# Finer pipelining of the last expert tile and of the closing combine, normalise and store phase

A Trainium2 kernel in raw Bass, reviewed for correctness before it was run.

## The reference

~~~python
import numpy as np
import jax
import jax.numpy as jnp
def _softmax(x, axis=-1):
    return jax.nn.softmax(x, axis=axis)
def _gelu(x):
    return jax.nn.gelu(x, approximate=True)
def _silu(x):
    return jax.nn.silu(x)
def _sigmoid(x):
    return jax.nn.sigmoid(x)
def _layernorm(x, axis=-1, eps=1e-05):
    m = jnp.mean(x, axis=axis, keepdims=True)
    v = jnp.var(x, axis=axis, keepdims=True)
    return (x - m) / jnp.sqrt(v + eps)
def _scatter_add(tgt, idx, src, axis=0):
    return tgt.at[idx].add(src)
def _segment_sum(src, seg, n):
    return jax.ops.segment_sum(src, seg, n)
kernel_name = 'mk_sandwich_d1_jaxref_r8_7156fe'
def setup_inputs(seed: int=0):
    np.random.seed(seed)
    _w = jnp.asarray
    def _L0_attn_setup():
        import jax, jax.numpy as jnp
        import numpy as np
        N_EMBD = 128
        N_HEAD = 16
        HEAD_SIZE = 64
        LN_EPS = 0.001
        key = jax.random.key(seed)
        ks = jax.random.split(key, 7)
        B, S, D, H, E = (4, 256, N_EMBD, N_HEAD, HEAD_SIZE)
        x = jax.random.normal(ks[0], (B, S, D), dtype=jnp.float32)
        scale = 1.0 / np.sqrt(D)
        Wq = jax.random.normal(ks[1], (H, D, E), dtype=jnp.float32) * scale
        Wk = jax.random.normal(ks[2], (H, D, E), dtype=jnp.float32) * scale
        Wv = jax.random.normal(ks[3], (H, D, E), dtype=jnp.float32) * scale
        Wo = jax.random.normal(ks[4], (H * E, D), dtype=jnp.float32) * scale
        gamma = jnp.ones((D,), dtype=jnp.float32)
        beta = jnp.zeros((D,), dtype=jnp.float32)
        return {'x': x, 'Wq': Wq, 'Wk': Wk, 'Wv': Wv, 'Wo': Wo, 'gamma': gamma, 'beta': beta}
    _L0_attn_in = _L0_attn_setup()
    def _L0_ffn_setup():
        import jax, jax.numpy as jnp
        import numpy as np
        S, B, H, F, E, K = (256, 4, 128, 512, 8, 2)
        key = jax.random.key(seed)
        k1, k2, k3, k4 = jax.random.split(key, 4)
        scale_h = 1.0 / np.sqrt(H)
        scale_f = 1.0 / np.sqrt(F)
        return {'x': jax.random.normal(k1, (S, B, H), dtype=jnp.float32), 'router_w': jax.random.normal(k2, (H, E), dtype=jnp.float32) * scale_h, 'w1': jax.random.normal(k3, (E, H, F), dtype=jnp.float32) * scale_h, 'w2': jax.random.normal(k4, (E, F, H), dtype=jnp.float32) * scale_f}
    _L0_ffn_in = _L0_ffn_setup()
    _d = {'L0_attn_x': _L0_attn_in['x'], 'L0_attn_Wq': _L0_attn_in['Wq'], 'L0_attn_Wk': _L0_attn_in['Wk'], 'L0_attn_Wv': _L0_attn_in['Wv'], 'L0_attn_Wo': _L0_attn_in['Wo'], 'L0_attn_gamma': _L0_attn_in['gamma'], 'L0_attn_beta': _L0_attn_in['beta'], 'L0_ffn_router_w': _L0_ffn_in['router_w'], 'L0_ffn_w1': _L0_ffn_in['w1'], 'L0_ffn_w2': _L0_ffn_in['w2']}
    _x0 = _d['L0_attn_x']
    _d['L0_attn_x'] = jax.random.normal(jax.random.fold_in(jax.random.key(seed), 1), (16, 256, 128), dtype=_x0.dtype)
    del _x0
    return _d
def reference(L0_attn_x, L0_attn_Wq, L0_attn_Wk, L0_attn_Wv, L0_attn_Wo, L0_attn_gamma, L0_attn_beta, L0_ffn_router_w, L0_ffn_w1, L0_ffn_w2):
    def _L0_attn_ref(x, Wq, Wk, Wv, Wo, gamma, beta):
        import jax, jax.numpy as jnp
        import numpy as np
        N_EMBD = 128
        N_HEAD = 16
        HEAD_SIZE = 64
        LN_EPS = 0.001
        B, S, D = x.shape
        H, _, E = Wq.shape
        q = jnp.einsum('bsd,hde->bhse', x, Wq)
        k = jnp.einsum('bsd,hde->bhse', x, Wk)
        v = jnp.einsum('bsd,hde->bhse', x, Wv)
        scores = jnp.einsum('bhse,bhte->bhst', q, k)
        causal = jnp.tril(jnp.ones((S, S), dtype=bool))
        scores = jnp.where(causal, scores / jnp.sqrt(jnp.float32(E)), jnp.float32(-jnp.inf))
        attn = jax.nn.softmax(scores, axis=-1)
        out = jnp.einsum('bhst,bhte->bhse', attn, v)
        heads = out.transpose(0, 2, 1, 3).reshape(B, S, H * E)
        y = x + heads @ Wo
        mu = jnp.mean(y, axis=-1, keepdims=True)
        var = jnp.mean(jnp.square(y - mu), axis=-1, keepdims=True)
        y = (y - mu) * jax.lax.rsqrt(var + LN_EPS) * gamma + beta
        return y
    def _L0_ffn_ref(x, router_w, w1, w2):
        import jax, jax.numpy as jnp
        import numpy as np
        S, B, H, F, E, K = (256, 4, 128, 512, 8, 2)
        s, b, h = x.shape
        xt = x.reshape(-1, h)
        logits = xt @ router_w
        probs = jax.nn.softmax(logits, axis=-1)
        top_p, top_i = jax.lax.top_k(probs, K)
        out = jnp.zeros_like(xt)
        for e in range(E):
            gate_e = jnp.sum(jnp.where(top_i == e, top_p, 0.0), axis=-1)
            hidden = jax.nn.gelu(xt @ w1[e], approximate=True)
            out = out + gate_e[:, None] * (hidden @ w2[e])
        return out.reshape(s, b, h)
    x = L0_attn_x
    x = x + _layernorm(_L0_attn_ref(_layernorm(x, axis=-1), L0_attn_Wq, L0_attn_Wk, L0_attn_Wv, L0_attn_Wo, L0_attn_gamma, L0_attn_beta), axis=-1)
    x = x + _layernorm(_L0_ffn_ref(_layernorm(x, axis=-1), L0_ffn_router_w, L0_ffn_w1, L0_ffn_w2), axis=-1)
    return x
_drawn_inputs = setup_inputs
def setup_inputs(seed=0):
    import zlib
    import numpy as np
    out = dict(_drawn_inputs(seed))
    spreads = {'L0_attn_gamma': (1.0, 0.2), 'L0_attn_beta': (0.0, 0.1)}
    factors = {}
    for name, (base, spread) in spreads.items():
        noise = np.random.default_rng([zlib.crc32(name.encode()), seed]).standard_normal(out[name].shape)
        drawn = base * np.exp(spread * noise) if base else spread * noise
        out[name] = jnp.asarray(drawn.astype(out[name].dtype))
    for name, factor in factors.items():
        out[name] = (out[name] * factor).astype(out[name].dtype)
    return out
~~~

## The kernel before

This version passed the check below.

Parts that the change does not touch are left out, as marked.

~~~python
from contextlib import ExitStack
import concourse.bass as bass
from concourse import mybir
ALU = mybir.AluOpType
ACT = mybir.ActivationFunctionType
F32 = mybir.dt.float32
F32R = mybir.dt.float32r
BF16 = mybir.dt.bfloat16
U32 = mybir.dt.uint32
I32 = mybir.dt.int32
AX_X = mybir.AxisListType.X
P = 128
LN_EPS = 1e-5
ATT_EPS = 1e-3
MASKED = -3.0e38
def sandwich_kernel(nc, x, wq, wk, wv, wo, gamma, beta, router_w, w1, w2, out):
    B, S, D = x.shape
    H, _, E = wq.shape
    NE, _, F = w1.shape
    T = S // P
    NP = H // 2
    NF = F // P
    NT = B * T
    GT = 4
    NG = NT // GT
    N = NT * P
    K = 2
    ROWS = 2 * P
    CAP = N + ROWS
    TILES = K * N // ROWS + NE - 1
    RING = 8
    EARLY = 2 * RING
    LATE = TILES - EARLY
    LOOP_END = TILES // RING * RING
    KNOWN = B - 4
    assert EARLY * ROWS <= K * T * KNOWN * P - NE * (ROWS - 1)
    REC = D + 4
    C_ID, C_GATE = D, D + 1
    UNUSED = TILES - K * N // ROWS
    assert (D, E, T, NP, F) == (P, P // 2, 2, 8, 512) and NT % GT == 0
    x_tiles = x.rearrange("b (p t) d -> b p t d", p=P)
    sent = nc.dram_tensor("sent_rows", ((NE + 1) * CAP, REC), F32, kind="Internal").ap()
    back = nc.dram_tensor("expert_rows", (K * N + (NE + UNUSED) * ROWS, D), F32, kind="Internal").ap()
    back_groups = back[0:K * N, :].rearrange("(g p r k) d -> g p r k d", g=NG, p=P, r=K)
    out_groups = out.rearrange("(g b) (p t) d -> g p b t d", g=NG, p=P)
    with ExitStack() as ctx:
        def sb(name, shape, dt=F32):
            return ctx.enter_context(nc.sbuf_tensor(name, shape, dt))
        def bank(name):
            return ctx.enter_context(nc.psum_tensor(name, [P, 512], F32))
        sems = {}
        def sem(name):
            if name not in sems:
                sems[name] = ctx.enter_context(nc.semaphore(name))
# ... lines 55 to 125 left out
        pad_rec = sb("pad_rec", [P, NE, 2, REC])
        tile_no = sb("tile_no", [1, TILES])
        ones_row = sb("ones_row", [1, NE])
        cnt_f = sb("cnt_f", [1, NE])
# ... lines 130 to 139 left out
        tile_e = sb("tile_e", [1, LATE])
        tile_s = sb("tile_s", [1, LATE])
        tile_r = sb("tile_r", [1, LATE])
        expert_of = sb("expert_of", [1, TILES + RING], I32)
        row_of = sb("row_of", [1, TILES], I32)
        pad_row = sb("pad_row", [1, NE], I32)
        got = sb("got", [P, RING, 2, REC])
        gT = wv_hi[:].rearrange("p (s i r) -> p s i r", s=2, i=2)
        w1_e = wqk_hi[:].rearrange("p i c -> p (i c)").rearrange("p (s i f) -> p s i f", s=2, i=2)
        hidT = sb("hidT", [P, 2, NF, ROWS])
        yo = v_sb[:].rearrange("p t c -> p (t c)")[:, 0:RING * ROWS].rearrange("p (k t d) -> p k t d", k=RING, t=2)
        zz = w1_in[:].rearrange("p e f -> p (e f)").rearrange("p (s r k d) -> p s r k d", s=4, r=K, k=GT)
        zn = hidT[:, 0].rearrange("p c r -> p (c r)").rearrange("p (s k d) -> p s k d", s=2, k=GT)
        y_out = sb("y_out", [P, 2, GT, D])
        PARTS = [(g, 0, GT) for g in range(NG - 1)] + [(NG - 1, 0, GT // 2), (NG - 1, GT // 2, GT // 2)]
        NPART = len(PARTS)
        SC = [ctx.enter_context(nc.psum_tensor(f"SC{n}", [P, 2, 512], F32)) for n in range(2)]
        PT0, PT1O, M, A = (bank(n) for n in ("PT0", "PT1O", "M", "A"))
        O = PT1O[:, S:2 * S]
        LATE_Q, EARLY_Q = slice(0, S), slice(S, S + P)
        qk_mm, qk_sb = sem("qk_mm"), sem("qk_sb")
        s_mm = sem("s_mm")
        mx = sem("mx")
        exp_done = sem("exp_done")
        rc, nrm = sem("rc"), sem("nrm")
        t0_mm, t1_mm = sem("t0_mm"), sem("t1_mm")
        pt0_sb, pt1_sb = sem("pt0_sb"), sem("pt1_sb")
        pv_mm, o_sb = sem("pv_mm"), sem("o_sb")
        got_ld = [sem(f"got_ld{k}") for k in range(RING)]
        back_st = [sem(f"back_st{k}") for k in range(RING)]
        zz_ld = [sem(f"zz_ld{k}") for k in range(4)]
        out_st = [sem(f"out_st{k}") for k in range(2)]
        v_mm, v_done = sem("v_mm"), sem("v_done")
        wq_ld = [sem(f"wq_ld{g}") for g in range(2)]
        wk_ld = [sem(f"wk_ld{g}") for g in range(2)]
        w1_in_f, w1_hi_f, w1_lo_f = (w[:].rearrange("p e f -> p (e f)") for w in (w1_in, w1_hi, w1_lo))
        W1_BATCHES = 2
        W1_SLICE = NE * F // (NP * W1_BATCHES)
        block = ctx.enter_context(nc.Block())
        out_bank, rows_bank = M[:, 0:2 * D], PT0[:, 0:ROWS]
        sum_bank = (SC[0][:, 0], SC[0][:, 1], SC[1][:, 0], SC[1][:, 1])
        def before_out(attending):
            first = T * D if attending else T * D + 2 * T * NE
            return A[:, first:first + (T + 1) * NE]
        def logits_out(attending):
            first = T * D + (T + 1) * NE if attending else T * D
            return A[:, first:first + T * NE]
        LAG = 2
        def over_batches(body):
            for b in range(B):
                body(b)
        def half_cols(g):
            return slice(g * H * E // 2, (g + 1) * H * E // 2)
        def there(b, back=0):
            return not isinstance(b, int) or 0 <= b - back < B
        STEPS = NP // 2
        def v_turn(b, u):
            if u == STEPS - 1:
                return (0, 0, 4 * b + 5) if there(b, -1) else None
            return ((1, 0, 4 * b + 2), (0, 1, 4 * b + 3), (1, 1, 4 * b + 4))[u]
        def is_last(b):
            return isinstance(b, int) and b == B - 1
        def at(b, n, size):
            return slice(b * n, b * n + size) if isinstance(b, int) else bass.ds(b * n, size)
        @block.sync
        def _(sp):
            sp.dma_start(x_in[:], x_tiles[0]).then_inc(sem("x_in_ld"), 16)
            def load_qk(g):
                hs = slice(8 * g, 8 * g + 8)
                for i, (src, loaded) in enumerate(((wq, wq_ld[g]), (wk, wk_ld[g]))):
                    sp.dma_start(wqk_in[:, i, half_cols(g)].rearrange("p (h e) -> p h e", h=8),
                                 src[hs].rearrange("h d e -> d h e")).then_inc(loaded, 16)
# ... lines 212 to 236 left out
            def batch(b):
# ... lines 238 to 240 left out
                if there(b, 1):
                    if there(b, 2):
                        sp.wait_ge(sem("x1_done"), b - 1)
                    sp.dma_start(x_res[:], x_tiles[b - 1]).then_inc(sem("x_res_ld"), 16)
                if isinstance(b, int) and b < 2:
                    expert_weights(b)
            def table_values(row, largest, why):
# ... lines 248 to 250 left out
            def load_tiles(it, n=RING):
                rows = table_values(row_of[0:1, at(it, RING, n)], NE * CAP + (UNUSED - 1) * ROWS,
                                    "a tile's rows are in its expert's region or the unused tiles' after the last")
                for k in range(n):
                    if not (isinstance(it, int) and it == 0):
                        sp.wait_ge(back_st[k], 32 * it)
                    sp.dma_start(got[:, k], sent[bass.ds(rows[k], ROWS), :].rearrange("(t p) c -> p t c", p=P))\
                        .then_inc(got_ld[k], 16)
            def pads():
# ... lines 260 to 271 left out
            for it in range(1, EARLY // RING):
                load_tiles(it)
            pads()
            sp.wait_ge(sem("sent_st"), 16 * K * NT)
            sp.wait_ge(sem("pad_st"), 16 * NE)
            sp.wait_ge(sem("spare_st"), 16 * UNUSED)
            sp.wait_ge(sem("table_ok"), 1)
            with sp.Fori(EARLY // RING, TILES // RING) as it:
                load_tiles(it)
            load_tiles(TILES // RING, TILES - LOOP_END)
            for k in range(RING):
                sp.wait_ge(back_st[k], 32 * (TILES // RING + (k < TILES - LOOP_END)))
            def load_results(g):
                sp.dma_start(zz[:, g % 4], back_groups[g]).then_inc(zz_ld[g % 4], 16)
            for g in range(4):
                load_results(g)
            for n in range(NPART + 2):
                if n + 4 < NG:
                    sp.wait_ge(sem("z_sum"), n + 1)
                    load_results(n + 4)
                if n >= 2:
                    g, first, size = PARTS[n - 2]
                    sp.wait_ge(sem("y_out_done"), n - 1)
                    sp.dma_start(out_groups[g][:, first // T:(first + size) // T],
                                 y_out[:, n % 2, 0:size].rearrange("p (b t) d -> p b t d", t=T)).then_inc(out_st[n % 2], 16)
            for k in range(2):
                sp.wait_ge(out_st[k], 16 * len(PARTS[k::2]))
        @block.tensor
        def _(pe):
            mm = nc.tensor.matmul
            def x_transpose(b):
                pe.wait_ge(sem("xn_done"), b + 1)
                for t in range(T):
                    last = nc.tensor.transpose(M[:, t * P:(t + 1) * P], xn[b % 2][:, t, :], ident[:])
                last.then_inc(sem("xt_mm"), 1)
            def keep_busy(dst, n):
                for _ in range(n):
                    mm(dst[:, 0:S], ident_bf[:], mask[:].rearrange("p n t -> p (n t)"), start=True, stop=True,
                       skip_group_check=True)
            pe.wait_ge(sem("ident_ok"), 1)
            pe.wait_ge(sem("mask_ok"), 1)
            keep_busy(PT0, 13)
            x_transpose(0)
            keep_busy(PT0, 6)
            def product3(dst, a_hi, a_lo, b_hi, b_lo, start=True):
                mm(dst, a_hi, b_hi, start=start, stop=False, skip_group_check=True)
                mm(dst, a_hi, b_lo, start=False, stop=False, skip_group_check=True)
                return mm(dst, a_lo, b_hi, start=False, stop=True, skip_group_check=True)
            def qk_proj(c, dst=M, at_start=False):
                cs = slice(c * P, (c + 1) * P)
# ... lines 322 to 331 left out
            def scores(par):
                heads = [(k, slice(k * E, (k + 1) * E)) for k in range(2)]
                for k, r in heads:
                    mm(SC[par][:, k, LATE_Q], qk[r, par, 0, P:S], qk[r, par, 1, :], start=True, stop=False,
                       skip_group_check=True)
                for k, r in heads:
                    mm(SC[par][:, k, EARLY_Q], qk[r, par, 0, 0:P], qk[r, par, 1, 0:P], start=False, stop=False,
                       skip_group_check=True)
            def masks(par):
                for k in range(2):
                    last = mm(SC[par][:, k, P:S + P], ident_bf[:], mask[:].rearrange("p n t -> p (n t)"),
                              start=False, stop=True, skip_group_check=True)
                last.then_inc(s_mm, 1)
# ... lines 345 to 395 left out
            def step(b, u):
# ... lines 397 to 459 left out
                if k >= 1:
                    pe.wait_ge(pt0_sb, p)
                    pe.wait_ge(pt1_sb, p)
                    pe.wait_ge(v_done, 4 * b if u == 0 else 4 * b + 2 if u < 3 else 4 * b + 4)
                    pv_two((c - 2) % NP)
                if u == 1 and there(b, -1):
# ... lines 466 to 522 left out
            def rows_before(r, dst, fresh):
# ... lines 524 to 527 left out
                for g, terms in groups:
                    for n, (lhs, t) in enumerate(terms):
                        last = mm(dst[:, g * NE:(g + 1) * NE], lhs[:], sel_bf[:, t, :],
                                  start=(fresh and g == 0), stop=(n == len(terms) - 1), skip_group_check=True)
                last.then_inc(sem("before_mm"), 1)
            w2f = w2_sb[:].rearrange("p e c d -> p (e c d)")
            assert F == NF * D
            def experts(first, n):
                return list(nc.values_load_multi_w_load_instructions(
# ... lines 537 to 539 left out
            def rows_T(n, k, it, dst):
                pe.wait_ge(got_ld[k], 16 * (it + 1))
                if not (isinstance(n, int) and n < 2):
                    pe.wait_ge(sem("g_split"), n)
                for t in range(2):
                    last = nc.tensor.transpose(dst[:, t * P:(t + 1) * P], got[:, k, t, 0:D], ident[:])
                last.then_inc(sem("gT_mm"), 1)
            def up(n, s):
                pe.wait_ge(sem("w1_e"), n + 1)
                pe.wait_ge(sem("g_split"), n + 1)
                if not (isinstance(n, int) and n < 2):
                    pe.wait_ge(sem("gelu"), 2 * n - 2)
                for c in range(NF):
                    fs = slice(c * P, (c + 1) * P)
                    last = product3(SC[s][:, c // 2, c % 2 * ROWS:(c % 2 + 1) * ROWS],
                                    w1_e[:, s, 0, fs], w1_e[:, s, 1, fs], gT[:, s, 0, :], gT[:, s, 1, :],
                                    start=(c % 2 == 0))
                    if c % 2 == 1:
                        last.then_inc(sem("up_mm"), 1)
            def down(n, s, e):
                pe.wait_ge(sem("gelu"), 2 * n + 2)
                if isinstance(n, int) and n == 0:
                    pe.wait_ge(sem("g_split"), 2)
                else:
                    pe.wait_ge(sem("yo_done"), n)
                w2_e = w2f[:, bass.ds(e, F)]
                for t in range(2):
                    for c in range(NF):
                        last = mm(out_bank[:, t * D:(t + 1) * D], hidT[:, s, c, t * P:(t + 1) * P],
                                  w2_e[:, c * D:(c + 1) * D], start=(t == 0 and c == 0), stop=(c == NF - 1),
                                  skip_group_check=True)
                last.then_inc(sem("out_mm"), 1)
            def ahead_step(it, k):
                n = it * RING + k
                if not (isinstance(n, int) and n + 1 >= TILES):
                    up(n + 1, (k + 1) % 2)
                if not (isinstance(n, int) and n + 2 >= TILES):
                    rows_T(n + 2, (k + 2) % RING, it + (k + 2) // RING, rows_bank)
            def ring(it, n=RING):
                e = experts(it * RING, n)
                for k in range(n):
                    ahead_step(it, k)
                    down(it * RING + k, k % 2, e[k])
            def first_rows():
# ... lines 584 to 593 left out
                    n = it * RING + k
                    if n:
                        ahead_step(it, k)
                    in_front_of_down(n)
                    down(n, k % 2, e[k])
                    behind_down(n)
            pe.wait_ge(sem("table_ok"), 1)
            with pe.Fori(EARLY // RING, TILES // RING) as it:
                ring(it)
            ring(TILES // RING, TILES - LOOP_END)
            for _ in range(9):
                mm(PT0[:], ident[:], wo_sb[:, 0:4].rearrange("p c d -> p (c d)"), start=True, stop=True, skip_group_check=True)
            for g in range(NG):
                pe.wait_ge(zz_ld[g % 4], 16 * (g // 4 + 1))
                if g >= 4:
                    pe.wait_ge(sem("zn_done"), g - 3)
                for r in range(K):
                    last = mm(sum_bank[g % 4][:], ident[:], zz[:, g % 4, r].rearrange("p t d -> p (t d)"),
                              start=(r == 0), stop=(r == K - 1))
                last.then_inc(sem("z_sum"), 1)
        @block.vector
        def _(dve):
            v = nc.vector
            def stats(kind, src, tiles, done):
                for t in range(tiles):
                    last = v.bn_stats(stat[kind][:, t, :], src[:, t, :])
                return last
            def moments(kind, tiles):
                for t in range(tiles):
                    last = v.bn_aggr(mv[kind][:, t, :], stat[kind][:, t, :])
                return last
            def normalise(kind, dst, src, tiles):
# ... lines 626 to 640 left out
            def maxima(p):
                par = p % 2
                dve.wait_ge(s_mm, p + 1)
                v.tensor_reduce(nmax[:, par, 1, :], SC[par][:, :, EARLY_Q], AX_X, ALU.max, negate=True)
                v.tensor_reduce(nmax[:, par, 0, :], SC[par][:, :, LATE_Q], AX_X, ALU.max, negate=True).then_inc(mx, 1)
            def reciprocals(p):
                dve.wait_ge(exp_done, p + 1)
                v.reciprocal(rden[:, p % 2], den[:, p % 2]).then_inc(rc, 1)
            def normalise_pair(p, between=None):
                slot, par = p % 4, p % 2
                dve.wait_ge(rc, p + 1)
                v.tensor_tensor(prob[:, slot, :, 1:3, :], prob[:, slot, :, 1:3, :],
                                rden[:, par, 0, :].unsqueeze(2).unsqueeze(3).broadcast_to([P, 2, 2, P]), ALU.mult)
                if between:
# ... lines 655 to 826 left out
            def router(r, j):
# ... lines 828 to 862 left out
                if j == 5:
# ... lines 864 to 868 left out
                    dve.drain()
                    v.tensor_tensor(sel_bf[:], sel[0][:], sel[1][:], ALU.add).then_inc(sem("sel_ok"), 1)
                if j == 6:
                    if not (isinstance(r, int) and r == 0):
# ... lines 873 to 916 left out
            def second_norm(b):
                dve.drain()
                v.tensor_tensor(z2[:], z1[:], gamma_t[:], ALU.mult)
                dve.drain()
                v.tensor_tensor(z2[:], z2[:], beta_t[:], ALU.add).then_inc(sem("z2_done"), 1)
            def second_stats(b):
                dve.wait_ge(sem("z2_done"), b + 1)
                layer_stats("z", z2, T, b + 1)
            def finish(b):
                dve.wait_ge(sem("rstd_z"), b + 1)
                normalise("z", z3, z2, T).then_inc(sem("z3_done"), 1)
                if is_last(b):
                    dve.drain()
                    dve.wait_ge(sem("x_res_ld"), 16 * B)
                    v.tensor_tensor(x1[:, at(b, T, T), :], x_res[:], z3[:], ALU.add).then_inc(sem("x1_done"), 1)
            def tables_cleared():
                dve.wait_ge(sem("consts_ok"), 1)
# ... lines 934 to 1027 left out
            for n in range(EARLY):
# ... lines 1029 to 1038 left out
                second_turn(n)
            with dve.Fori(EARLY // RING, TILES // RING) as it:
                e = experts(it * RING + 2, RING)
                for k in range(RING):
                    tile_step(it * RING + k, k, e[k])
            e = experts(LOOP_END + 2, TILES - LOOP_END - 2)
            for k in range(TILES - LOOP_END - 2):
                tile_step(LOOP_END + k, k, e[k])
            for n in range(NPART + 2):
                if n < NPART:
                    g, first, size = PARTS[n]
                    o = f"o{n % 2}"
                    dve.wait_ge(sem("z_sum"), g + 1)
                    for t in range(size):
                        v.bn_stats(stat[o][:, t, :], sum_bank[g % 4][:, (first + t) * D:(first + t + 1) * D])
                    dve.drain()
                    if n >= 2:
                        dve.wait_ge(sem("zn_done"), n - 1)
                    for t in range(size):
                        q = v.bn_aggr(mv[o][:, t, :], stat[o][:, t, :])
                    q.then_inc(sem("mv_o"), 1)
                if 1 <= n <= NPART:
                    h = n - 1
                    o = f"o{h % 2}"
                    size = PARTS[h][2]
                    dve.wait_ge(sem("rstd_o"), h + 1)
                    v.scalar_tensor_tensor(shift[:, h % 2, 0:size], mv[o][:, 0:size, 0], -1.0, rstd[o][:, 0:size],
                                           ALU.mult, ALU.mult).then_inc(sem("shift_ok"), 1)
                if n >= 2:
                    h = n - 2
                    g, first, size = PARTS[h]
                    dve.wait_ge(sem("zn_done"), h + 1)
                    if h >= 2:
                        dve.wait_ge(out_st[h % 2], 16 * (h // 2))
                    v.tensor_tensor(y_out[:, h % 2, 0:size], x1[:, g * GT + first:g * GT + first + size, :],
                                    zn[:, h % 2, 0:size], ALU.add).then_inc(sem("y_out_done"), 1)
        @block.scalar
        def _(act):
            a = nc.scalar
            def xt_copy(b):
                act.wait_ge(sem("xt_mm"), b + 1)
                a.activation(xt_st[:].rearrange("d (p t) -> d t p", t=T), M[:, 0:S].rearrange("d (t p) -> d t p", t=T),
                             ACT.Copy).then_inc(sem("xt_st"), 1)
            def qk_copy(p, src=M):
                act.wait_ge(qk_mm, p + 1)
                a.activation(qk[:, p % 2], src[:].rearrange("p (i s) -> p i s", i=2), ACT.Copy).then_inc(qk_sb, 1)
            def exps_early(p, k):
                slot, par = p % 4, p % 2
                act.wait_ge(mx, p + 1)
                return a.activation(prob[:, slot, k, 0, :], SC[par][:, k, EARLY_Q], ACT.Exp,
                                    bias=nmax[:, par, 1, k:k + 1], accum_out=den[:, par, 1, k:k + 1])
            def exps_late(p, k):
                slot, par = p % 4, p % 2
                act.wait_ge(mx, p + 1)
                return a.activation(prob[:, slot, k, 1:3, :].rearrange("p n t -> p (n t)"), SC[par][:, k, LATE_Q],
                                    ACT.Exp, bias=nmax[:, par, 0, k:k + 1], accum_out=den[:, par, 0, k:k + 1])
            def pT0_copy(p):
                act.wait_ge(t0_mm, p + 1)
                a.activation(pT0[:, p % 2], PT0[:].rearrange("p (k s) -> p k s", k=2), ACT.Copy).then_inc(pt0_sb, 1)
            def v_copy(n, t, half_of_heads):
                act.wait_ge(v_mm, n)
                a.activation(v_sb[:, t, half_of_heads * 512:half_of_heads * 512 + 512], M[:], ACT.Copy)\
                    .then_inc(v_done, 1)
            def o_copy(k):
                act.wait_ge(pv_mm, k)
                a.activation(hT[:].rearrange("c n (t p) -> c n t p", t=T), PT1O[:].rearrange("c (n p t) -> c n t p", n=2, t=T),
                             ACT.Copy).then_inc(o_sb, 1)
            def xfT_copy(src, r):
                act.wait_ge(sem("xfT_mm"), r + 1)
                a.activation(xfT[:], src[:, 0:S], ACT.Copy).then_inc(sem("xfT_sb"), 1)
            def router_exp(r):
                act.wait_ge(sem("lg_done"), r + 1)
                a.activation(ex[:], lg[:], ACT.Exp).then_inc(sem("rexp"), 1)
            def records(r):
                if r:
                    act.wait_ge(sem("sent_st"), 16 * K * T * r)
                for k in range(K):
                    last = a.activation(rec[k][:, :, 0:D], xf[:], ACT.Copy)
                last.then_inc(sem("rec_ok"), 1)
            def qk_high(g):
                cs = half_cols(g)
                for i, (loaded, scale) in enumerate(((wq_ld[g], float(E) ** -0.5), (wk_ld[g], 1.0))):
                    act.wait_ge(loaded, 16)
                    a.activation(wqk_hi[:, i, cs], wqk_in[:, i, cs], ACT.Copy, scale=scale)\
                        .then_inc(sem("wqk_h"), 1)
            qk_high(0)
            xt_copy(0)
            act.wait_ge(sem("wv_ld"), 16)
            a.activation(wv_hi[:], wv_in[:], ACT.Copy).then_inc(sem("wv_h"), 1)
            qk_copy(0)
            qk_copy(1, PT0)
            qk_high(1)
            def step(b, u):
# ... lines 1132 to 1159 left out
                if u == 1 and there(b, -1):
                    act.wait_ge(sem("xt_split"), b + 1)
                    xt_copy(b + 1)
                if u == 1 and there(b, 2):
# ... lines 1164 to 1190 left out
            def pad_rows():
                act.wait_ge(sem("pads_known"), 1)
                act.wait_ge(sem("pad_ok"), 2)
                return nc.values_load_multi_w_load_instructions(
                    pad_row[0:1, :], engines=[mybir.EngineType.Activation], min_val=0, max_val=NE * CAP - ROWS,
                    skip_runtime_bounds_check_because="an expert gets N rows at most, its region has CAP")[1]
            def store_pads(first, end):
                for e in range(first, end):
                    nc.scalar.dma_start(sent[bass.ds(pads[e], ROWS), :].rearrange("(t p) c -> p t c", p=P), pad_rec[:, e])\
                        .then_inc(sem("pad_st"), 16)
            def gelu(n, s, halves=range(2)):
                for u in halves:
                    act.wait_ge(sem("up_mm"), 2 * n + u + 1)
                    if not (isinstance(n, int) and n < 2):
                        act.wait_ge(sem("out_mm"), n - 1)
                    a.activation(hidT[:, s, 2 * u:2 * u + 2, :].rearrange("p c r -> p (c r)"), SC[s][:, u, :],
                                 ACT.Gelu_apprx_tanh).then_inc(sem("gelu"), 1)
            def gated(n, k, it):
                act.wait_ge(sem("out_mm"), n + 1)
                if not (isinstance(it, int) and it == 0):
                    act.wait_ge(back_st[k], 32 * it)
                for t in range(2):
                    last = a.activation(yo[:, k, t, :], out_bank[:, t * D:(t + 1) * D], ACT.Copy,
                                        scale=got[:, k, t, C_GATE:C_GATE + 1])
                last.then_inc(sem("yo_done"), 1)
            def tile_step(it, k):
                n = it * RING + k
                if not (isinstance(n, int) and n + 1 >= TILES):
                    gelu(n + 1, (k + 1) % 2)
                gated(n, k, it)
            over_batches(batch)
            last_pairs()
            for it in range(EARLY // RING):
                for k in range(RING):
                    n = it * RING + k
                    if n:
                        gelu(n + 1, (n + 1) % 2)
                    between(n)
                    gated(n, k, it)
                    if n == 10:
                        pads[:] = pad_rows()
                        store_pads(NE // 2, 3 * NE // 4)
                    if n == 11:
                        store_pads(3 * NE // 4, NE)
            with act.Fori(EARLY // RING, TILES // RING) as it:
                for k in range(RING):
                    tile_step(it, k)
            for k in range(TILES - LOOP_END):
                tile_step(TILES // RING, k)
            for n, (g, first, size) in enumerate(PARTS):
                h = n % 2
                act.wait_ge(sem("shift_ok"), n + 1)
                if n >= 2:
                    act.wait_ge(sem("y_out_done"), n - 1)
                for t in range(size):
                    last_op = a.activation(zn[:, h, t, :], sum_bank[g % 4][:, (first + t) * D:(first + t + 1) * D], ACT.Identity,
                                           bias=shift[:, h, t:t + 1], scale=rstd[f"o{h}"][:, t:t + 1])
                last_op.then_inc(sem("zn_done"), 1)
        @block.gpsimd
        def _(pool):
            q = nc.gpsimd
            q.memset(ident[:], 0.0)
            q.memset(half[:], -0.5)
            q.memset(ln_eps[:], LN_EPS)
            q.memset(att_eps[:], ATT_EPS)
            q.memset(mask[:], 0.0).then_inc(sem("p_set"), 1)
            pool.wait_ge(sem("p_set"), 1)
            q.affine_select(out=ident[:], in_=ident[:], compare_op=ALU.not_equal, fill=1.0, base=0,
                            pattern=[[-1, P]], channel_multiplier=1).then_inc(sem("ident_ok"), 1)
            pool.wait_ge(sem("ident_ok"), 1)
            q.tensor_copy(ident_bf[:], ident[:])
            q.affine_select(out=mask[:], in_=mask[:], compare_op=ALU.is_ge, fill=MASKED, base=0,
                            pattern=[[0, 2], [-1, P]], channel_multiplier=1).then_inc(sem("mask_ok"), 1)
            def inverse_root(kind, tiles, eps, n):
                pool.wait_ge(sem(f"mv_{kind}"), n)
                q.tensor_tensor(ve[kind][:, 0:tiles], mv[kind][:, 0:tiles, 1], eps[:, 0:tiles], ALU.add)\
                    .then_inc(sem(f"ve_{kind}"), 1)
                pool.wait_ge(sem(f"ve_{kind}"), n)
# ... lines 1269 to 1278 left out
            q.iota(iota_e[:], pattern=[[0, T], [1, NE]], base=0, channel_multiplier=0,
                   allow_small_or_imprecise_dtypes=True)
            q.iota(ids[:], pattern=[[GT, K], [1, T]], base=0, channel_multiplier=K * GT,
                   allow_small_or_imprecise_dtypes=True)
            q.iota(base0[:], pattern=[[CAP, NE]], base=0, channel_multiplier=0,
                   allow_small_or_imprecise_dtypes=True)
            q.iota(tile_no[:], pattern=[[1, TILES]], base=0, channel_multiplier=0,
                   allow_small_or_imprecise_dtypes=True).then_inc(sem("iota_ok"), 1)
            pool.wait_ge(sem("iota_ok"), 1)
# ... lines 1288 to 1294 left out
            def tail(b):
                inverse_root("a", T, att_eps, b + 1)
                if not is_last(b):
                    pool.wait_ge(sem("z1_done"), b + 1)
                    q.tensor_tensor(z2[:], z1[:], gamma_t[:], ALU.mult).then_inc(sem("z_g"), 1)
                    pool.wait_ge(sem("z_g"), b + 1)
                    q.tensor_tensor(z2[:], z2[:], beta_t[:], ALU.add).then_inc(sem("z2_done"), 1)
            def tail_end(b):
                inverse_root("z", T, ln_eps, b + 1)
                if not is_last(b):
                    pool.wait_ge(sem("z3_done"), b + 1)
                    pool.wait_ge(sem("x_res_ld"), 16 * b + 16)
                    q.tensor_tensor(x1[:, at(b, T, T), :], x_res[:], z3[:], ALU.add).then_inc(sem("x1_done"), 1)
            up_mm, out_mm = sem("up_mm"), sem("out_mm")
            def send(r, choices=range(K), made=None, count=0):
# ... lines 1310 to 1312 left out
                for k in choices:
                    for t in range(T):
                        if t and made:
                            pool.wait_ge(made, count)
                        q.indirect_dma_start(sent, bass.IndirectOffsetOnAxis(ap=slot[:, k, t:t + 1], axis=0),
                                             rec[k][:, t, :], None).then_inc(sem("sent_st"), 16)
            def store(n, k, made=None, count=0):
                pool.wait_ge(sem("yo_done"), n + 1)
                q.sem_inc(sem("store_turn"), 1)
                for t in range(2):
# ... lines 1323 to 1325 left out
                    q.indirect_dma_start(
                        back, bass.IndirectOffsetOnAxis(ap=got[:, k, t, C_ID:C_ID + 1].bitcast(I32), axis=0),
                        yo[:, k, t, :], None).then_inc(back_st[k], 16)
            def early_stores(first, n):
                for m in range(first, n):
# ... lines 1331 to 1344 left out
            def batch(b):
                if isinstance(b, int) and b == LAG + 1:
                    pool.wait_ge(sem("spare_st"), 16 * UNUSED)
                    pad_ids(UNUSED)
                if isinstance(b, int) and b == 0:
                    inverse_root("x", T, ln_eps, 2)
                if there(b, 2) and there(b, 1):
# ... lines 1352 to 1363 left out
            inverse_root("f", T, ln_eps, B - 1)
            store(0, 0, up_mm, 6)
            tail(B - 1)
            send(B - 3, [0], out_mm, 2)
            store(1, 1, up_mm, 8)
            send(B - 3, [1], out_mm, 3)
            tail_end(B - 1)
            early_stores(2, 4)
            inverse_root("f", T, ln_eps, B)
            early_stores(4, 6)
            send(B - 2, [0], out_mm, 8)
            early_stores(6, 7)
            send(B - 2, [1])
            early_stores(7, 8)
            send(B - 1)
            early_stores(8, EARLY)
            with pool.Fori(EARLY // RING, TILES // RING) as it:
                for k in range(RING):
                    store(it * RING + k, k, up_mm, 2 * (it * RING + k) + 6)
            for n in range(LOOP_END, TILES - 2):
                store(n, n % RING, up_mm, 2 * n + 6)
            for n in range(TILES - 2, TILES):
                store(n, n % RING)
            for n, (g, first, size) in enumerate(PARTS):
                o = f"o{n % 2}"
                pool.wait_ge(sem("mv_o"), n + 1)
                q.tensor_tensor(ve[o][:, 0:size], mv[o][:, 0:size, 1], ln_eps[:, 0:size], ALU.add).then_inc(sem("ve_o"), 1)
                pool.wait_ge(sem("ve_o"), n + 1)
                q.tensor_tensor(rstd[o][:, 0:size], ve[o][:, 0:size], half[:, 0:size], ALU.pow).then_inc(sem("rstd_o"), 1)
_INS = ["L0_attn_x", "L0_attn_Wq", "L0_attn_Wk", "L0_attn_Wv", "L0_attn_Wo", "L0_attn_gamma", "L0_attn_beta",
        "L0_ffn_router_w", "L0_ffn_w1", "L0_ffn_w2"]
def kernel(**inputs):
    import numpy as np
    import concourse.bacc as bacc
    from concourse.bass_utils import run_bass_kernel_spmd
    nc = bacc.Bacc("TRN2", target_bir_lowering=False, num_devices=1)
    arrays, args = {}, []
    for name in _INS:
        a = np.ascontiguousarray(inputs[name])
        arrays[name] = a
        args.append(nc.dram_tensor(name, a.shape, mybir.dt.from_np(a.dtype), kind="ExternalInput").ap())
    out = nc.dram_tensor("out", arrays["L0_attn_x"].shape, F32, kind="ExternalOutput").ap()
# ... lines 1406 to 1409 left out
~~~

## The change

The change shortens the tail of the kernel. The last expert tile's down projection is split over two PSUM banks, so that its first half can be gated and stored while the second half is still being multiplied. In the closing phase the first and last groups are cut into halves that are loaded, summed, normalised and stored separately. The sums rotate over all eight PSUM banks, and the normalised rows and outputs rotate over four slots laid over `hidT` and `prob`, so the engines wait on each other less.

~~~diff
--- before.py
+++ after.py
@@ -148,11 +148,13 @@
         w1_e = wqk_hi[:].rearrange("p i c -> p (i c)").rearrange("p (s i f) -> p s i f", s=2, i=2)
         hidT = sb("hidT", [P, 2, NF, ROWS])
         yo = v_sb[:].rearrange("p t c -> p (t c)")[:, 0:RING * ROWS].rearrange("p (k t d) -> p k t d", k=RING, t=2)
         zz = w1_in[:].rearrange("p e f -> p (e f)").rearrange("p (s r k d) -> p s r k d", s=4, r=K, k=GT)
-        zn = hidT[:, 0].rearrange("p c r -> p (c r)").rearrange("p (s k d) -> p s k d", s=2, k=GT)
-        y_out = sb("y_out", [P, 2, GT, D])
-        PARTS = [(g, 0, GT) for g in range(NG - 1)] + [(NG - 1, 0, GT // 2), (NG - 1, GT // 2, GT // 2)]
+        zn = hidT[:].rearrange("p h c r -> p (h c r)").rearrange("p (s k d) -> p s k d", s=4, k=GT)
+        y_out = [prob[:, s].rearrange("p h n t -> p (h n t)")[:, 0:GT * D].rearrange("p (k d) -> p k d", k=GT)
+                 for s in range(4)]
+        PARTS = [(g, h * GT // 2, GT // 2) if g in (0, NG - 1) else (g, 0, GT)
+                 for g in range(NG) for h in range(2) if h == 0 or g in (0, NG - 1)]
         NPART = len(PARTS)
         SC = [ctx.enter_context(nc.psum_tensor(f"SC{n}", [P, 2, 512], F32)) for n in range(2)]
         PT0, PT1O, M, A = (bank(n) for n in ("PT0", "PT1O", "M", "A"))
         O = PT1O[:, S:2 * S]
@@ -167,18 +169,19 @@
         pv_mm, o_sb = sem("pv_mm"), sem("o_sb")
         got_ld = [sem(f"got_ld{k}") for k in range(RING)]
         back_st = [sem(f"back_st{k}") for k in range(RING)]
         zz_ld = [sem(f"zz_ld{k}") for k in range(4)]
-        out_st = [sem(f"out_st{k}") for k in range(2)]
+        out_st = [sem(f"out_st{k}") for k in range(4)]
         v_mm, v_done = sem("v_mm"), sem("v_done")
         wq_ld = [sem(f"wq_ld{g}") for g in range(2)]
         wk_ld = [sem(f"wk_ld{g}") for g in range(2)]
         w1_in_f, w1_hi_f, w1_lo_f = (w[:].rearrange("p e f -> p (e f)") for w in (w1_in, w1_hi, w1_lo))
         W1_BATCHES = 2
         W1_SLICE = NE * F // (NP * W1_BATCHES)
         block = ctx.enter_context(nc.Block())
         out_bank, rows_bank = M[:, 0:2 * D], PT0[:, 0:ROWS]
-        sum_bank = (SC[0][:, 0], SC[0][:, 1], SC[1][:, 0], SC[1][:, 1])
+        last_banks = M, A
+        sum_bank = (SC[0][:, 0], SC[0][:, 1], SC[1][:, 0], SC[1][:, 1], M, A, PT1O, PT0)
         def before_out(attending):
             first = T * D if attending else T * D + 2 * T * NE
             return A[:, first:first + (T + 1) * NE]
         def logits_out(attending):
@@ -280,23 +283,26 @@
                 load_tiles(it)
             load_tiles(TILES // RING, TILES - LOOP_END)
             for k in range(RING):
                 sp.wait_ge(back_st[k], 32 * (TILES // RING + (k < TILES - LOOP_END)))
-            def load_results(g):
-                sp.dma_start(zz[:, g % 4], back_groups[g]).then_inc(zz_ld[g % 4], 16)
-            for g in range(4):
-                load_results(g)
+            def load_results(n):
+                g, first, size = PARTS[n]
+                sp.dma_start(zz[:, g % 4, :, first:first + size], back_groups[g][:, :, first:first + size])\
+                    .then_inc(zz_ld[g % 4], 16)
+            for n in range(5):
+                load_results(n)
             for n in range(NPART + 2):
-                if n + 4 < NG:
+                if n >= 1 and n + 4 < NPART:
                     sp.wait_ge(sem("z_sum"), n + 1)
                     load_results(n + 4)
                 if n >= 2:
                     g, first, size = PARTS[n - 2]
                     sp.wait_ge(sem("y_out_done"), n - 1)
                     sp.dma_start(out_groups[g][:, first // T:(first + size) // T],
-                                 y_out[:, n % 2, 0:size].rearrange("p (b t) d -> p b t d", t=T)).then_inc(out_st[n % 2], 16)
-            for k in range(2):
-                sp.wait_ge(out_st[k], 16 * len(PARTS[k::2]))
+                                 y_out[(n - 2) % 4][:, 0:size].rearrange("p (b t) d -> p b t d", t=T))\
+                        .then_inc(out_st[(n - 2) % 4], 16)
+            for k in range(4):
+                sp.wait_ge(out_st[k], 16 * len(PARTS[k::4]))
         @block.tensor
         def _(pe):
             mm = nc.tensor.matmul
             def x_transpose(b):
@@ -556,20 +562,22 @@
                                     start=(c % 2 == 0))
                     if c % 2 == 1:
                         last.then_inc(sem("up_mm"), 1)
             def down(n, s, e):
+                parted = isinstance(n, int) and n == TILES - 1
                 pe.wait_ge(sem("gelu"), 2 * n + 2)
                 if isinstance(n, int) and n == 0:
                     pe.wait_ge(sem("g_split"), 2)
                 else:
                     pe.wait_ge(sem("yo_done"), n)
                 w2_e = w2f[:, bass.ds(e, F)]
                 for t in range(2):
                     for c in range(NF):
-                        last = mm(out_bank[:, t * D:(t + 1) * D], hidT[:, s, c, t * P:(t + 1) * P],
-                                  w2_e[:, c * D:(c + 1) * D], start=(t == 0 and c == 0), stop=(c == NF - 1),
+                        last = mm((last_banks[t] if parted else out_bank)[:, t * D:(t + 1) * D], hidT[:, s, c, t * P:(t + 1) * P],
+                                  w2_e[:, c * D:(c + 1) * D], start=((t == 0 or parted) and c == 0), stop=(c == NF - 1),
                                   skip_group_check=True)
-                last.then_inc(sem("out_mm"), 1)
+                    if t == 1 or parted:
+                        last.then_inc(sem("out_mm"), 1)
             def ahead_step(it, k):
                 n = it * RING + k
                 if not (isinstance(n, int) and n + 1 >= TILES):
                     up(n + 1, (k + 1) % 2)
@@ -602,14 +610,15 @@
                 ring(it)
             ring(TILES // RING, TILES - LOOP_END)
             for _ in range(9):
                 mm(PT0[:], ident[:], wo_sb[:, 0:4].rearrange("p c d -> p (c d)"), start=True, stop=True, skip_group_check=True)
-            for g in range(NG):
-                pe.wait_ge(zz_ld[g % 4], 16 * (g // 4 + 1))
-                if g >= 4:
-                    pe.wait_ge(sem("zn_done"), g - 3)
+            for n, (g, first, size) in enumerate(PARTS):
+                pe.wait_ge(zz_ld[g % 4], 16 * sum(h % 4 == g % 4 for h, _, _ in PARTS[0:n + 1]))
+                if n >= 8:
+                    pe.wait_ge(sem("zn_done"), n - 7)
                 for r in range(K):
-                    last = mm(sum_bank[g % 4][:], ident[:], zz[:, g % 4, r].rearrange("p t d -> p (t d)"),
+                    last = mm(sum_bank[n % 8][:, 0:size * D], ident[:],
+                              zz[:, g % 4, r, first:first + size].rearrange("p t d -> p (t d)"),
                               start=(r == 0), stop=(r == K - 1))
                 last.then_inc(sem("z_sum"), 1)
         @block.vector
         def _(dve):
@@ -1047,11 +1056,11 @@
             for n in range(NPART + 2):
                 if n < NPART:
                     g, first, size = PARTS[n]
                     o = f"o{n % 2}"
-                    dve.wait_ge(sem("z_sum"), g + 1)
+                    dve.wait_ge(sem("z_sum"), n + 1)
                     for t in range(size):
-                        v.bn_stats(stat[o][:, t, :], sum_bank[g % 4][:, (first + t) * D:(first + t + 1) * D])
+                        v.bn_stats(stat[o][:, t, :], sum_bank[n % 8][:, t * D:(t + 1) * D])
                     dve.drain()
                     if n >= 2:
                         dve.wait_ge(sem("zn_done"), n - 1)
                     for t in range(size):
@@ -1067,12 +1076,12 @@
                 if n >= 2:
                     h = n - 2
                     g, first, size = PARTS[h]
                     dve.wait_ge(sem("zn_done"), h + 1)
-                    if h >= 2:
-                        dve.wait_ge(out_st[h % 2], 16 * (h // 2))
-                    v.tensor_tensor(y_out[:, h % 2, 0:size], x1[:, g * GT + first:g * GT + first + size, :],
-                                    zn[:, h % 2, 0:size], ALU.add).then_inc(sem("y_out_done"), 1)
+                    if h >= 4:
+                        dve.wait_ge(out_st[h % 4], 16 * (h // 4))
+                    v.tensor_tensor(y_out[h % 4][:, 0:size], x1[:, g * GT + first:g * GT + first + size, :],
+                                    zn[:, h % 4, 0:size], ALU.add).then_inc(sem("y_out_done"), 1)
         @block.scalar
         def _(act):
             a = nc.scalar
             def xt_copy(b):
@@ -1204,8 +1213,14 @@
                     if not (isinstance(n, int) and n < 2):
                         act.wait_ge(sem("out_mm"), n - 1)
                     a.activation(hidT[:, s, 2 * u:2 * u + 2, :].rearrange("p c r -> p (c r)"), SC[s][:, u, :],
                                  ACT.Gelu_apprx_tanh).then_inc(sem("gelu"), 1)
+            def gated_last(n, k):
+                act.wait_ge(back_st[k], 32 * (n // RING))
+                for t in range(2):
+                    act.wait_ge(sem("out_mm"), n + 1 + t)
+                    a.activation(yo[:, k, t, :], last_banks[t][:, t * D:(t + 1) * D], ACT.Copy,
+                                 scale=got[:, k, t, C_GATE:C_GATE + 1]).then_inc(sem("yo_done"), 1)
             def gated(n, k, it):
                 act.wait_ge(sem("out_mm"), n + 1)
                 if not (isinstance(it, int) and it == 0):
                     act.wait_ge(back_st[k], 32 * it)
@@ -1216,9 +1231,12 @@
             def tile_step(it, k):
                 n = it * RING + k
                 if not (isinstance(n, int) and n + 1 >= TILES):
                     gelu(n + 1, (k + 1) % 2)
-                gated(n, k, it)
+                if isinstance(n, int) and n == TILES - 1:
+                    gated_last(n, k)
+                else:
+                    gated(n, k, it)
             over_batches(batch)
             last_pairs()
             for it in range(EARLY // RING):
                 for k in range(RING):
@@ -1239,12 +1257,12 @@
                 tile_step(TILES // RING, k)
             for n, (g, first, size) in enumerate(PARTS):
                 h = n % 2
                 act.wait_ge(sem("shift_ok"), n + 1)
-                if n >= 2:
-                    act.wait_ge(sem("y_out_done"), n - 1)
+                if n >= 4:
+                    act.wait_ge(sem("y_out_done"), n - 3)
                 for t in range(size):
-                    last_op = a.activation(zn[:, h, t, :], sum_bank[g % 4][:, (first + t) * D:(first + t + 1) * D], ACT.Identity,
+                    last_op = a.activation(zn[:, n % 4, t, :], sum_bank[n % 8][:, t * D:(t + 1) * D], ACT.Identity,
                                            bias=shift[:, h, t:t + 1], scale=rstd[f"o{h}"][:, t:t + 1])
                 last_op.then_inc(sem("zn_done"), 1)
         @block.gpsimd
         def _(pool):
@@ -1381,10 +1399,10 @@
                 for k in range(RING):
                     store(it * RING + k, k, up_mm, 2 * (it * RING + k) + 6)
             for n in range(LOOP_END, TILES - 2):
                 store(n, n % RING, up_mm, 2 * n + 6)
-            for n in range(TILES - 2, TILES):
-                store(n, n % RING)
+            store(TILES - 2, (TILES - 2) % RING)
+            store(TILES - 1, (TILES - 1) % RING, sem("yo_done"), TILES + 1)
             for n, (g, first, size) in enumerate(PARTS):
                 o = f"o{n % 2}"
                 pool.wait_ge(sem("mv_o"), n + 1)
                 q.tensor_tensor(ve[o][:, 0:size], mv[o][:, 0:size, 1], ln_eps[:, 0:size], ALU.add).then_inc(sem("ve_o"), 1)
~~~

## The check

The check is the build for the chip, then a run in the instruction-level simulator with its race detector on. The run must end, and the outputs must be finite and agree with the reference within bounds. The ways it can end:

A. it passes
B. a data race: two accesses to the same memory (SBUF, PSUM or DRAM) that nothing orders, a PSUM bank conflict among them
C. a semaphore race: a wait that different increments can meet, or an increment or clear that is not ordered with a wait and can change what the wait sees
D. deadlock or hang: instructions wait on each other for ever, whether the build finds the cycle, the simulator stops, or the run times out
E. NaN or inf turns up in an output or on the way
F. wrong values: finite, but they differ from the reference by more than the check allows
G. a read of memory that was never written or still holds another tile's data, or an access out of bounds
H. the build refuses the kernel: no space, an operand or instruction that the hardware rules do not allow, or a check of the builder such as low-precision accumulation
I. the chip stops the program with an error

## The review, before the run

Sizes: B=16, NT=32, NG=8, TILES=39, LOOP_END=32. The new `PARTS` has ten entries: (0,0,2), (0,2,2), groups 1 to 6 whole, (7,0,2), (7,2,2). Their `g % 4` slots are 0,0,1,2,3,0,1,2,3,3.

**Result loads and `zz_ld` (least trusted).** SP runs `for n in range(5): load_results(n)` with no wait between the calls. Parts 0 and 1 are both group 0, so both DMAs end in `.then_inc(zz_ld[g % 4], 16)` on `zz_ld[0]`.
- PE waits `16 * sum(...)`, which is 16 for part 0 and 32 for part 1. While both loads are in flight, 16 does not identify load 0.
- The Trainium skill's DMA page says a DMA's increment arrives as separate +1s from up to 16 engines, and that completion is not FIFO per issuing engine. Load 1's increments can therefore help satisfy part 0's wait, and PE would read `zz[:, 0, r, 0:2]` before it has landed.
- The pattern recurs on `zz_ld[3]`. Load 8 is issued after `z_sum >= 5` and load 9 after `z_sum >= 6`. Nothing makes SP wait for load 8 first, while PE waits for 32 and then 48.
- The old code issued one load per group, and the next load in a slot waited for `z_sum`, so one DMA was in flight per semaphore. `got_ld`, `wq_ld`, `wk_ld` and `out_st` follow the same rule. No line closes this suspicion.

**Reuse of `zz` slots.** Load 5 overwrites slot 0 after `z_sum >= 2`, when both halves of group 0 are consumed. Loads 6, 7 and 8 wait for 3, 4 and 5. Load 9 waits for 6. Safe.

**PSUM banks.** `sum_bank[n % 8]` names eight distinct banks. Parts 8 and 9 reuse banks 0 and 1 after `zn_done >= n - 7`, that is 1 and 2. That covers ACT's read and, through `shift_ok`, DVE's `bn_stats`.
- M and A were last read by `gated_last`. PE reaches them after a `zz_ld` wait, and SP issues the loads only after every `back_st` total, which follows `yo_done` 40.
- PT0 is last read for `g_split`, which `up(38)` waits for. PT1O is idle since attention.

**Last tile.** Only n=38 is an int equal to `TILES - 1`, in `ring(4, 7)` and in ACT's `tile_step(4, 6)`.
- `out_mm` ends at 40, and `gated_last` waits 39 and then 40.
- `yo_done` ends at 40. Pool's `store` waits 39 and is then given `yo_done, TILES + 1` = 40 for the second half.
- `start` is set at c=0 in both M and A. PE waits `yo_done >= 38` before overwriting M.
- `back_st[6]` is awaited at 128 before `yo` is rewritten and at 160 by SP. Safe.

**`zn` and `y_out`.** `hidT` has 2·4·256 = 2048 elements, which is 4·4·128. All down matmuls precede `z_sum`, so nothing reads `hidT` any more.
- A `zn` slot is rewritten after `y_out_done >= n - 3`, which covers part n-4.
- Each `prob` slot appears to hold 2·3·128 = 768 elements, and 512 are used. The declaration is not shown. A 4-byte type fits the transposes into F32 PSUM; a 2-byte type would make the SP store a cast.
- DVE waits `out_st[h % 4] >= 16 * (h // 4)` before reuse, so one store is in flight per semaphore. The final totals are 3, 3, 2, 2 stores. Safe.

**Statistics buffers.** `mv`, `rstd` and `shift` still alternate by parity. DVE waits `zn_done >= n - 1` before `bn_aggr`, which protects the values of part n-2. Safe.

**Deadlock.** SP at n=5 needs `z_sum` 6, which needs load 5, issued at n=1. PE's part 8 needs `zn_done` 1, which needs nothing later. DVE's part 4 needs store 0, issued at SP's n=2. No cycle.

**Shapes.** `back_groups[g][:, :, first:first+size]` matches `zz[:, g % 4, :, first:first + size]`. The output slices use whole batches, since `first` and `size` are even. Numerics are unchanged.

The one open fault is the shared load semaphore. It is a wait that different increments can meet. If the detector trusted the order of DMAs on one queue, the run would pass; if it reported the unprotected read instead, the failure would be a data race.

A 20%, B 8%, C 64%, D 2%, E 1%, F 1%, G 1%, H 3%, I 0%.

Forecast: C

## The result

The version failed with a semaphore race.

~~~text
SemaphoreRace: PE (I-6926) waits for semaphore $129 zz_ld0 >= 16, which can be met by SP (I-454) (incremented it to 16) and also by SP (I-455) (incremented it to 32): on hardware the wait may pass after either.
~~~

## The repair

A later version passed the same check. Against the failing version:

~~~diff
--- before.py
+++ after.py
@@ -163,19 +163,19 @@
         s_mm = sem("s_mm")
         mx = sem("mx")
         exp_done = sem("exp_done")
         rc, nrm = sem("rc"), sem("nrm")
         t0_mm, t1_mm = sem("t0_mm"), sem("t1_mm")
         pt0_sb, pt1_sb = sem("pt0_sb"), sem("pt1_sb")
         pv_mm, o_sb = sem("pv_mm"), sem("o_sb")
         got_ld = [sem(f"got_ld{k}") for k in range(RING)]
         back_st = [sem(f"back_st{k}") for k in range(RING)]
-        zz_ld = [sem(f"zz_ld{k}") for k in range(4)]
+        zz_ld = [sem(f"zz_ld{n}") for n in range(NPART)]
         out_st = [sem(f"out_st{k}") for k in range(4)]
         v_mm, v_done = sem("v_mm"), sem("v_done")
         wq_ld = [sem(f"wq_ld{g}") for g in range(2)]
         wk_ld = [sem(f"wk_ld{g}") for g in range(2)]
         w1_in_f, w1_hi_f, w1_lo_f = (w[:].rearrange("p e f -> p (e f)") for w in (w1_in, w1_hi, w1_lo))
         W1_BATCHES = 2
         W1_SLICE = NE * F // (NP * W1_BATCHES)
         block = ctx.enter_context(nc.Block())
         out_bank, rows_bank = M[:, 0:2 * D], PT0[:, 0:ROWS]
@@ -281,19 +281,19 @@
             sp.wait_ge(sem("table_ok"), 1)
             with sp.Fori(EARLY // RING, TILES // RING) as it:
                 load_tiles(it)
             load_tiles(TILES // RING, TILES - LOOP_END)
             for k in range(RING):
                 sp.wait_ge(back_st[k], 32 * (TILES // RING + (k < TILES - LOOP_END)))
             def load_results(n):
                 g, first, size = PARTS[n]
                 sp.dma_start(zz[:, g % 4, :, first:first + size], back_groups[g][:, :, first:first + size])\
-                    .then_inc(zz_ld[g % 4], 16)
+                    .then_inc(zz_ld[n], 16)
             for n in range(5):
                 load_results(n)
             for n in range(NPART + 2):
                 if n >= 1 and n + 4 < NPART:
                     sp.wait_ge(sem("z_sum"), n + 1)
                     load_results(n + 4)
                 if n >= 2:
                     g, first, size = PARTS[n - 2]
                     sp.wait_ge(sem("y_out_done"), n - 1)
@@ -606,19 +606,19 @@
                     down(n, k % 2, e[k])
                     behind_down(n)
             pe.wait_ge(sem("table_ok"), 1)
             with pe.Fori(EARLY // RING, TILES // RING) as it:
                 ring(it)
             ring(TILES // RING, TILES - LOOP_END)
             for _ in range(9):
                 mm(PT0[:], ident[:], wo_sb[:, 0:4].rearrange("p c d -> p (c d)"), start=True, stop=True, skip_group_check=True)
             for n, (g, first, size) in enumerate(PARTS):
-                pe.wait_ge(zz_ld[g % 4], 16 * sum(h % 4 == g % 4 for h, _, _ in PARTS[0:n + 1]))
+                pe.wait_ge(zz_ld[n], 16)
                 if n >= 8:
                     pe.wait_ge(sem("zn_done"), n - 7)
                 for r in range(K):
                     last = mm(sum_bank[n % 8][:, 0:size * D], ident[:],
                               zz[:, g % 4, r, first:first + size].rearrange("p t d -> p (t d)"),
                               start=(r == 0), stop=(r == K - 1))
                 last.then_inc(sem("z_sum"), 1)
         @block.vector
         def _(dve):
~~~

## Which parts matter

Each of these was run through the same check:

- only the part of the repair at lines 172 to 172 (from `zz_ld = [sem(f"zz_ld{k}") for k in range(4)]`) of the failing version: failed with a semaphore race, as before
- only the part of the repair at lines 290 to 290 (from `.then_inc(zz_ld[g % 4], 16)`) of the failing version: was refused by the build ("IndexError: list index out of range /   line 1424, in kernel: sandwich_kernel(nc, *args, out) /   line 207, in sandwich_kernel: @block.sync")
- only the part of the repair at lines 615 to 615 (from `pe.wait_ge(zz_ld[g % 4], 16 * sum(h % 4 == g % 4 for h, _, _ in PARTS[`) of the failing version: was refused by the build ("IndexError: list index out of range /   line 1424, in kernel: sandwich_kernel(nc, *args, out) /   line 305, in sandwich_kernel: @block.tensor")
- the repair without its part at lines 172 to 172 (from `zz_ld = [sem(f"zz_ld{k}") for k in range(4)]`) of the failing version: was refused by the build ("IndexError: list index out of range /   line 1424, in kernel: sandwich_kernel(nc, *args, out) /   line 207, in sandwich_kernel: @block.sync")
- the repair without its part at lines 290 to 290 (from `.then_inc(zz_ld[g % 4], 16)`) of the failing version: failed with a semaphore race, as before
- the repair without its part at lines 615 to 615 (from `pe.wait_ge(zz_ld[g % 4], 16 * sum(h % 4 == g % 4 for h, _, _ in PARTS[`) of the failing version: deadlocked ("DeadlockException: Deadlock detected! / simulate(): machine quiescent with 66 timeline(s) still parked — deadlock: /   core 0 I-10245: parked on SemWait { wait: SyncWait { sync_type: semaphore, id: 165, ant_name: Some("z_sum"), wait_mode: sem_ge_imm, wait_value: Some(2), wait_reg: None }, receive_overhead_ns: 7 }")

## Why

The fault is that two loads, both in flight at once, count on one semaphore, while PE waits for an intermediate value of that count.

`PARTS` now has ten entries, and group 0 is split into parts 0 and 1. SP issues the first five loads back to back with `for n in range(5): load_results(n)`. Each load ends in `.then_inc(zz_ld[g % 4], 16)`. Parts 0 and 1 both have g = 0, so both increment `zz_ld[0]`, which goes to 16 and then 32.

PE waits for `16 * sum(h % 4 == g % 4 for h, _, _ in PARTS[0:n + 1])`. That is 16 for part 0 and 32 for part 1. At the wait for 16, nothing has held back load 1. Its increments can therefore supply some of the 16 while load 0 is still incomplete.

The message states this: the wait on `zz_ld0 >= 16` can be met by the instruction that brought the semaphore to 16 and also by the one that brought it to 32. The values and the semaphore fit the loads of parts 0 and 1.

The version before did not have this problem. Each group was one load, and the next load into a slot waited for `z_sum`. PE had by then already waited for the earlier load, so each semaphore had one DMA in flight.

By count, the pattern occurs a second time on `zz_ld[3]`. Load 8 is issued after `z_sum >= 5` and load 9 after `z_sum >= 6`. Neither wait depends on load 8 having landed, yet PE waits for 32 and then 48. The message names only `zz_ld0`, so a report on `zz_ld3` alone was not run. The other pairs that share a slot are separated: load 5, for example, is issued after `z_sum >= 2`, which follows PE's wait for 32 on `zz_ld[0]`.

The repair gives every part its own semaphore. It has three lines: ten semaphores in the list, `.then_inc(zz_ld[n], 16)` on the load, and `pe.wait_ge(zz_ld[n], 16)` on PE. Now exactly one DMA increments each semaphore, and the wait is for its full count. This is a cure, not a way round the checker. It also removes the second place.

The runs of parts show that all three lines are needed together.
- The longer list alone changes nothing: indices still run 0 to 3, and the race stays.
- Without the longer list, the load's index `n` reaches 4 in a list of four, and the build stops with an IndexError.
- Without the load's line, loads 0 and 1 still share `zz_ld[0]`, so PE's wait for 16 still races.
- Without PE's line, part 1 waits for 32 on `zz_ld[0]`, which now stops at 16. PE's second sum never happens, which agrees with the parked wait on `z_sum` for 2.

The rest of the change has no part in the failure: the split last tile, the eight `sum_bank` entries, and the four slots of `zn` and `y_out`. The repair left those lines alone, and the repaired version passed.

The evidence does not settle whether a smaller repair exists. Making PE wait for 32 before part 0, and for 48 before part 8, would use only the totals of loads in flight. It would give up the gain from splitting those loads, and it was not run.

## On a chip

It could do harm on a chip: PE could sum rows of `zz` that load 0 has not yet written, and since `zz` lies over `w1_in` those bytes would be old contents, giving wrong outputs with no error. This rests on the Trainium skill's page "DMA: Bandwidth & Descriptors", which says each DMA's up to 16 engines add to the semaphore separately and reports stale partitions seen on trn2 when two DMAs in flight shared one. No chip run is shown, and how often it would happen here is unknown.

## The review in hindsight

The review was right, and it put the fault under "least trusted". The deciding step was to list the `g % 4` slots of the ten parts as 0,0,1,2,3,0,1,2,3,3 and set them beside the loop that issues five loads with no wait. That showed two DMAs on `zz_ld[0]` against a PE wait for 16.

It then compared this with the version before, where `z_sum` kept one load in flight per semaphore. It also found the second place on `zz_ld[3]`, which the tool's message does not mention. It chose the semaphore race over the data race and held back some chance that order on one queue would be trusted; the run shows that the checker does not trust it for PE's wait on `zz_ld[0]`.

Its other closures (banks, `zn`, `y_out`, last tile, deadlock) agree with the repaired version, which passed with those lines unchanged.

## What to carry to other kernels

When a transfer is split into pieces, recount the DMAs that can be in flight on each completion semaphore. If a consumer waits for less than the total of those in flight, the count does not say which piece has landed, even when one engine issues them in order. Give each piece in flight its own semaphore, and change the declaration, the increment and the wait together: here each partial edit raced, failed to build or deadlocked.
